# A change to a kernel

A Trainium2 kernel in raw Bass. Each change is traced through the code before it is run; then its result is given, and at the end why.

## The inputs

From the reference program:

~~~python
kernel_name = 'mk_vit_tower_postln_d2_tok_img1024_r4_d6d796'
~~~

The reference program's inputs, by name, type and shape:

~~~text
x: float32 [16, 96, 96, 3]
L0_tok_W_proj: float32 [256, 768]
L0_tok_b_proj: float32 [256]
L0_tok_pos_emb: float32 [36, 256]
L0_attn_Wq: float32 [256, 256]
L0_attn_Wk: float32 [64, 256]
L0_attn_Wv: float32 [64, 256]
L0_attn_W1: float32 [1024, 256]
L0_attn_W2: float32 [256, 1024]
L0_ffn_fast_b: float32 [16, 16]
L0_ffn_w_fc: float32 [1024, 256]
L0_ffn_w_proj: float32 [256, 1024]
L0_ffn_u: float32 [1024, 16]
L0_ffn_v: float32 [16, 256]
L0_ffn_gate: float32 []
L1_attn_Wqkv: float32 [256, 768]
L1_attn_Wout: float32 [256, 256]
L1_ffn_ln_w: float32 [256]
L1_ffn_ln_b: float32 [256]
L1_ffn_router_w: float32 [256, 8]
L1_ffn_gate_w: float32 [8, 256, 512]
L1_ffn_up_w: float32 [8, 256, 512]
L1_ffn_down_w: float32 [8, 512, 256]
L1_ffn_sh_gate: float32 [256, 512]
L1_ffn_sh_up: float32 [256, 512]
L1_ffn_sh_down: float32 [512, 256]
~~~

## The kernel

This version passes the check below. Parts that the changes do not touch are left out, as marked.

~~~python
from contextlib import ExitStack
import numpy as np
import concourse.bass as bass
from concourse import mybir
ALU = mybir.AluOpType
ACT = mybir.ActivationFunctionType
F32 = mybir.dt.float32
F32R = mybir.dt.float32r
BF16 = mybir.dt.bfloat16
I32 = mybir.dt.int32
AX = mybir.AxisListType
P = 128
IMAGES = 16
SEQ = 36
TOK = IMAGES * SEQ
HALF = TOK // 2
PAD = 608
D = 256
DC = D // P
PATCH = 768
PC = PATCH // P
HID = 1024
HC = HID // P
HD = 16
KVW = 4 * HD
RANK = 16
TILE = 96
NT = TOK // TILE
TH = NT // 2
EXPERTS = 8
INNER = 512
IC = INNER // P
# ... lines 33 to 35 left out
SLOTS = EXPERTS
STEPS = TOK // PART - 1
assert SLOTS * PART >= TOK - PART
SETS = 4
EPS = 1e-5
# ... lines 41 to 44 left out
CONST = {}
# ... lines 46 to 51 left out
def program(nc, patches, w_patch, patch_bias, pos, qkv0, w1, w2, w_fc, w_proj, u, v, fast_b, gate, qkv1, w_out,
            ln_w, ln_b, ln_w_row, ln_b_row, router, experts, shared, consts, out):
    ctx = ExitStack()
    with ctx:
        def sb(name, shape, dt=F32):
            return ctx.enter_context(nc.sbuf_tensor(name, shape, dt))
        def sem(name):
            return ctx.enter_context(nc.semaphore(name))
# ... lines 60 to 74 left out
        pat_sb = under(6, 0, PC, TOK)
# ... lines 76 to 80 left out
        w1_sb = nc.alloc_sbuf_tensor_at("w1_sb", [P, DC, HID], F32, offset=next_place())
# ... lines 82 to 90 left out
        wo_sb = sb("wo_sb", [P, DC, D])
# ... lines 92 to 100 left out
        osb = late[:, 1536:2560].rearrange("p (n r d) -> p n r d", n=2, r=2)
# ... lines 102 to 105 left out
        oT = sb("oT", [P, DC, TOK])
# ... lines 107 to 132 left out
        ident, ones = const("ident"), const("ones")
# ... lines 134 to 136 left out
        smax, srec = sm(32), sm(32)
# ... lines 138 to 140 left out
        mhalf, rstd2 = sm(NT), sm(TH)
# ... lines 142 to 146 left out
        yrow = late[:, NT * D:NT * D + SLOTS * D].rearrange("p (a b) -> p a b", a=SLOTS)
        empty = late[:, NT * D + NT * ROW:NT * D + NT * ROW + ROW]
        sflat = soft[:, :, :, :].rearrange("p a b c -> p (a b c)")
        slot_x = sflat[:, 0:SLOTS * ROW].rearrange("p (a b) -> p a b", a=SLOTS)
        xsT = sflat[:, SLOTS * ROW:SLOTS * ROW + 2 * DC * SLOT].rearrange("p (n c t) -> p n c t", n=2, c=DC)
        shmid = big[:, 0:IC * TOK].rearrange("p (a b) -> p a b", a=IC)
        _b = IC * TOK
        mids = big[:, _b:_b + 2 * INNER].rearrange("p (n a) -> p n a", n=2)
        hmT = oT[:, :, :].rearrange("p a b -> p (a b)")[:, 0:2 * INNER].rearrange("p (n c t) -> p n c t", n=2, c=IC)
        lg, gt8, ohot, tmp8 = sm(48), sm(48), sm(48), sm(48)
        half, q4, ratio, here1, here2, ids8 = sm(TH), sm(TH), sm(NT), sm(NT), sm(NT), sm(SLOTS)
# ... lines 158 to 160 left out
        eslot = sm(SLOTS)
        ystats, ymv, yrstd = sm(6), sm(2 * SLOTS), sm(SLOTS)
        posi = sb("posi", [P, NT], I32)
        eint = sb("eint", [P, SLOTS], I32)
        wk = sb("wk", [P, SLOTS * EXPERTS])
        yidx = sb("yidx", [P, SLOTS], I32)
        bidx = sb("bidx", [P, SLOTS], I32)
        ps = ctx.enter_context(nc.psum_tensor("ps", [P, 8, 512], F32))
# ... lines 169 to 175 stand in the diff
        dve_step = sem("dve_step")
        embedded = sem("embedded")
        h_ready = sem("h_ready")
        pads_zero = sem("pads_zero")
        qk_done = sem("qk_done")
        w_grouped = sem("w_grouped")
# ... lines 182 to 188 left out
        k_ready = sem("k_ready")
        k_ready2 = sem("k_ready2")
        s_done = sem("s_done")
        s_sub = sem("s_sub")
        s_exp = sem("s_exp")
        ring_full = sem("ring_full")
# ... lines 195 to 200 stand in the diff
        hi_ready = sem("hi_ready")
        sq_ready = sem("sq_ready")
        x_hi_ready = sem("x_hi_ready")
        x_lo_ready = sem("x_lo_ready")
        t_hi_ready = sem("t_hi_ready")
# ... lines 206 to 209 left out
        mid_ready = sem("mid_ready")
        down_done = sem("down_done")
# ... lines 212 to 241 left out
        slot_ld = [sem(f"slot_ld{s}") for s in range(SLOTS)]
        xs_done, xs_out = sem("xs_done"), sem("xs_out")
        gu_done, th_done, mids_ready = sem("gu_done"), sem("th_done"), sem("mids_ready")
        gated = sem("gated")
        hmT_done, hmT_out = sem("hmT_done"), sem("hmT_out")
        y_done, y_sum = sem("y_done"), sem("y_sum")
        y_var, y_rstd, y_fin = sem("y_var"), sem("y_rstd"), sem("y_fin")
        y_st = [sem(f"y_st{i}") for i in range(2)]
        base_out = sem("base_out")
        base_ld = [sem(f"base_ld{s}") for s in range(SLOTS)]
# ... lines 252 to 261 left out
        def model(n, H):
            return 4 + 2 * H if n < 2 else 6 * H
        def normed(n, H):
            return 4 + 2 * H if n < 2 else 2 + 2 * H
        def shared_bank(t):
            return (2, 4, 6, 3, 5, 7)[t]
        def up_bank(i, g):
            return (4 if i == 1 else 6 if i % 2 else 0) + g
        def third(H, m):
# ... lines 271 to 276 stand in the diff
            return 3 if n < 2 else 4
        def raw_at(n):
            return 3 * n if n < 2 else 6 + 4 * (n - 2)
        def raw_bank(n, i):
            return (5 + i) if n == 1 else i
# ... lines 282 to 285 left out
        ring = {}
        for _layer in range(2):
            _steps = [("v", _layer, _s) for _s in range(SETS if _layer else 1)]
            for _s in range(SETS):
                _n = SETS * _layer + _s
# ... lines 291 to 293 left out
            _steps.append(("o", SETS * _layer + SETS - 1))
            for _step in _steps:
                ring[_step] = len(ring)
        def ring_bank(*step):
            return 4 + ring[step] % 2
        def values_at(n):
            return ring[("v", n // SETS, n % SETS if n >= SETS else n // 2)] + 1
        def h_at(stage, H):
            return 4 * stage + 2 * H + 2
        @block.sync
        def _(sp):
            def half_images(H, j):
# ... lines 306 to 314 stand in the diff
            for j in range(3):
                half_images(1, j)
            sp.dma_start(cst[:], consts).then_inc(L["consts"], 16)
            for dst, src in ((u_sb[:], u), (v_sb[:], v), (fb_sb[:], fast_b),
                             (gate_sb[:], gate), (lnw[:], ln_w), (lnb[:], ln_b), (router_sb[:], router)):
                sp.dma_start(dst, src).then_inc(L["small"], 16)
            sp.dma_start(fc_nat, w_fc).then_inc(L["fc"], 16)
            sp.dma_start(w1_sb[:], w1).then_inc(L["w1"], 16)
            sp.wait_ge(o_done, SETS)
            sp.dma_start(w2_sb[:], w2).then_inc(L["w2"], 16)
            sp.dma_start(proj_nat, w_proj).then_inc(L["proj"], 16)
            sp.dma_start(qkv1_sb[:], qkv1).then_inc(L["qkv1"], 16)
            sp.dma_start(wo_sb[:], w_out).then_inc(L["wo"], 16)
            for e in (0, 1, None, 2, 6, 7, 3, 4, 5):
                if e is None:
                    sp.wait_ge(tern_done, 4)
                    sp.dma_start(sh[:], shared).then_inc(L["shared"], 16)
                    continue
                if e == 2:
                    sp.wait_ge(down_done, 8)
                if e == 3:
                    sp.wait_ge(o_done, 2 * SETS)
                sp.dma_start(ex[:, e * EW:(e + 1) * EW], experts[e]).then_inc(in_ex[e], 16)
            sp.wait_ge(zero_ready, 2)
            for s in range(SLOTS):
                sp.dma_start(slot_in[s * SLOT:(s + 1) * SLOT, :], empty).then_inc(slots_zero, 16)
            sp.wait_ge(scattered, 16 * NT)
            for s in range(SLOTS):
                sp.dma_start(slot_x[:, s, :], slot_in[s * SLOT:(s + 1) * SLOT, :]).then_inc(slot_ld[s], 16)
            for H in range(2):
                sp.wait_ge(base_ready, TH * H + TH)
                sp.dma_start(base_rows[H * HALF:(H + 1) * HALF, :].rearrange("(t p) d -> p t d", p=TILE),
                             tm[0:TILE, TH * H:TH * H + TH, :]).then_inc(base_out, 16)
            sp.wait_ge(y_st[0], 16 * (SLOTS // 2))
            sp.wait_ge(y_st[1], 16 * (SLOTS // 2))
        @block.gpsimd
        def _(pool):
# ... lines 352 to 355 left out
            nc.gpsimd.memset(mhalf, -0.5).then_inc(consts_set, 1)
# ... lines 357 to 364 left out
            pool.wait_ge(L["consts"], 16)
            nc.gpsimd.tensor_copy(mask_bf[:, 0:P], ident).then_inc(mask_ready, 1)
# ... lines 367 to 373 left out
            pool.wait_ge(o_done, SETS)
            nc.gpsimd.memset(fb4[:, :, :], 0.0).then_inc(fb_zero, 1)
            pool.wait_ge(fb_zero, 1)
            pool.wait_ge(L["small"], 16 * 7)
            nc.gpsimd.tensor_copy(fb4[:, :, 0:RANK],
                                  fb_sb[:, :].unsqueeze(1).to_broadcast([RANK, 4, RANK])).then_inc(fb_ready, 1)
# ... lines 380 to 382 left out
            for i in range(2 * HC):
                pool.wait_ge(relu_ready, i + 1)
                if i >= 4:
                    pool.wait_ge(mid_ready, 2 * HC + i - 3)
                nc.gpsimd.tensor_tensor(squares[:, i % 4, :], relus[:, i % 4, :], relus[:, i % 4, :],
                                        ALU.mult).then_inc(sq_ready, 1)
            rsqrt(2)
            pool.wait_ge(up_done, 4 * HC)
            pool.wait_ge(mid_ready, 4 * HC)
            nc.gpsimd.memset(vflat[:, 0:512], 0.0).then_inc(v_again, 1)
            pool.wait_ge(v_again, 1)
            for hh in range(2):
                nc.gpsimd.memset(v17[64 * hh:64 * hh + 64, 0, 0:2, hh:16:2, HD:HD + 1], 1.0).then_inc(v_ones, 1)
                pool.wait_ge(v_ones, hh + 3)
            rsqrt(3)
            pool.wait_ge(down_done, 8)
# ... lines 399 to 412 left out
            pool.wait_ge(o_done, 2 * SETS)
# ... lines 414 to 416 left out
            pool.wait_ge(ring_full, ring[("o", 2 * SETS - 1)] + 1)
# ... lines 418 to 422 left out
            pool.wait_ge(slots_zero, 16 * SLOTS)
# ... lines 424 to 431 left out
            pool.wait_ge(scattered, 16 * NT)
            pool.wait_ge(slots_zero, 16 * SLOTS)
            for s in range(SLOTS):
                pool.indirect_dma_start(yrow[:, s, :], None, base_rows,
                                        bass.IndirectOffsetOnAxis(ap=bidx[:, s:s + 1], axis=0)
# ... lines 437 to 443 stand in the diff
                                        yrow[:, s, :], None, bounds_check=TOK - 1,
                                        oob_is_err=False).then_inc(y_st[s % 2], 16)
        @block.scalar
        def _(act):
            def rope_in(layer, H):
                n = 2 * layer + H
                for i in range(chunks_of(n)):
                    act.wait_ge(qk_done, raw_at(n) + i + 1)
                    nc.scalar.activation(raws[H][:, i * HALF:(i + 1) * HALF], ps[:, raw_bank(n, i), 0:HALF], ACT.Copy,
                                         scale=0.25 if i < 2 else 1.0).then_inc(raw_out, 1)
            def v_in_grouped(H):
                if H == 0:
                    act.wait_ge(v_ones, 2)
                act.wait_ge(ring_full, ring[("v", 0, H)] + 1)
                for q in range(2):
                    for hh in range(2):
                        src = ps[64 * q:64 * q + SEQ, ring_bank("v", 0, H), 0:4 * KVW].rearrange("p (a c) -> p a c", c=HD)
                        dst = v17[64 * hh:64 * hh + SEQ, q, 4 * H:4 * H + 4, :, 0:HD].rearrange(
                            "p r (k b e) d -> p (r k) b e d", k=4, b=2)
                        last = nc.scalar.activation(dst[:, :, :, hh, :],
                                                    src.unsqueeze(2).to_broadcast([SEQ, 16, 2, HD]), ACT.Copy)
                last.then_inc(ring_free, 1)
            def v_in(s):
                if s == 0:
                    act.wait_ge(v_ones, 4)
                act.wait_ge(ring_full, ring[("v", 1, s)] + 1)
# ... lines 470 to 475 left out
                last.then_inc(ring_free, 1)
            def softmax_exp(n):
                for h in range(2):
                    act.wait_ge(s_sub, 2 * n + h + 1)
                    x = soft[:, n % 2, 16 * h:16 * h + 16, 0:SEQ]
                    nc.scalar.activation(x, x, ACT.Exp).then_inc(s_exp, 1)
            def weights_in(n):
                for r in range(4):
                    act.wait_ge(ring_full, ring[("p", n, r)] + 1)
# ... lines 485 to 487 left out
                    nc.scalar.activation(pT[:, 4 * r:4 * r + 4, :, :], src, ACT.Copy).then_inc(ring_free, 1)
            def heads_out(n):
                s = n % SETS
                act.wait_ge(ring_full, ring[("o", n)] + 1)
                nc.scalar.activation(oT[:, :, s * 4 * SEQ:(s + 1) * 4 * SEQ].rearrange("p c (b i) -> p c b i", i=SEQ),
                                     bank(ring_bank("o", n)).rearrange("p (c b i) -> p c b i", c=DC, b=4)[:, :, :, 0:SEQ],
                                     ACT.Copy).then_inc(ring_free, 1)
# ... lines 495 to 499 left out
            def first_tanh(i):
                act.wait_ge(up_done, i + 1)
# ... lines 502 to 537 left out
            for k in range(PC):
                act.dma_start(wp_sb[:, k, :], w_patch[:, k, :]).then_inc(L[f"wp{k}"], 16)
            act.dma_start(qkv0_sb, qkv0).then_inc(L["qkv0"], 16)
            act.wait_ge(L["qkv0"], 16)
            for i, at in enumerate((0, 32, D)):
                src = qkv0_sb[:, :, at - at % D:at - at % D + D].rearrange("p k (g h) -> p k g h", g=4)
                nc.scalar.activation(qk0_sb[:, :, i * P:(i + 1) * P].rearrange("p k (g h) -> p k g h", g=4),
                                     src[:, :, :, at % D:at % D + 32], ACT.Copy).then_inc(w_grouped, 1)
# ... lines 546 to 551 left out
            def ternary_out(r):
# ... lines 553 to 557 left out
                nc.scalar.activation(dst, bank(r % 4), ACT.Copy).then_inc(tern_out, 1)
            def x_high(H):
                for m in range(2):
                    act.wait_ge(fm_done, 2 * H + m + 1)
                    nc.scalar.activation(x_hi[:, m, cols(H)], ps[:, 4 + 2 * H + m, 0:HALF],
                                         ACT.Copy).then_inc(x_hi_ready, 1)
            for r in range(2):
                act.wait_ge(u_done, r + 1)
                nc.scalar.activation(uT[:, r * 512:(r + 1) * 512], bank(r), ACT.Copy).then_inc(u_out, 1)
# ... lines 567 to 571 left out
            def low_rank(H):
                act.wait_ge(t_done, 2 * H + 1)
                nc.scalar.activation(t1[:, cols(H)], ps[0:RANK, 4 + 2 * H, 0:HALF], ACT.Copy).then_inc(t1_ready, 1)
            def high_part(H):
                act.wait_ge(t_done, 2 * H + 2)
                nc.scalar.activation(t4[:, cols(H)], ps[:, 5 + 2 * H, 0:HALF], ACT.Copy).then_inc(t_hi_ready, 1)
# ... lines 578 to 580 left out
            for i in range(2 * HC):
                act.wait_ge(up_done, 2 * HC + i + 1)
# ... lines 583 to 595 left out
            def shared_tanh(i):
                act.wait_ge(up_done, 4 * HC + 2 * i + 1)
                nc.scalar.activation(shmid[:, i % IC, cols(i // IC)], ps[:, up_bank(i, 0), 0:HALF], ACT.Tanh,
                                     scale=0.5).then_inc(sh_act, 1)
            def experts_rows(pair):
                act.wait_ge(xe_done, pair + 1)
                for t in (2 * pair, 2 * pair + 1):
                    nc.scalar.activation(xe[0:TILE, t, 0:D], ps[0:TILE, xe_bank(t), (t % 2) * D:(t % 2) * D + D],
                                         ACT.Copy, scale=score[0:TILE, t:t + 1]).then_inc(xe_ready, 1)
# ... lines 605 to 611 left out
            for i in range(2, 2 * IC):
                shared_tanh(i)
            def tokens_out(s):
# ... lines 615 to 617 left out
                nc.scalar.activation(xsT[:, s % 2, :, :], bank(0)[:, 0:2 * SLOT].rearrange("p (c t) -> p c t", c=DC),
                                     ACT.Copy).then_inc(xs_out, 1)
            def gate_tanh(s):
                act.wait_ge(gu_done, s + 1)
                if s >= 2:
                    act.wait_ge(hmT_done, s - 1)
                nc.scalar.activation(mids[:, s % 2, :], bank(1 + 2 * (s % 2)), ACT.Tanh, scale=0.5).then_inc(th_done, 1)
            tokens_out(0)
# ... lines 626 to 636 stand in the diff
                    tokens_out(s + 2)
        @block.vector
        def _(dve):
            chain = [0]
            def link(ins):
                chain[0] += 1
                ins.then_inc(dve_step, 1)
                dve.wait_ge(dve_step, chain[0])
            V = nc.vector
            def embedding(H, m):
                dve.wait_ge(embedded, 2 * H + m + 1)
                V.scalar_tensor_tensor(
                    hT[:, m, cols(H)].rearrange("p (b t) -> p b t", t=SEQ),
                    ps[:, 4 + 2 * H + m, 0:HALF].rearrange("p (b t) -> p b t", t=SEQ), pbias[:, m:m + 1],
                    pos_sb[:, m, :].unsqueeze(1).to_broadcast([P, 8, SEQ]), ALU.add, ALU.add).then_inc(h_ready, 1)
            V.memset(blank[:], 0.0).then_inc(blank_zero, 1)
            dve.wait_ge(L["bias"], 32)
            embedding(0, 0)
            embedding(0, 1)
            def ternary_scale(nat, half, nhalf, scale, name):
                dve.wait_ge(L[name], 16)
                link(V.tensor_reduce(scale, nat, AX.X, ALU.add, apply_absolute_value=True))
                link(V.tensor_scalar(scale, scale, 1.0 / nat.shape[2], 1e-5, ALU.mult, ALU.max))
                V.tensor_scalar(half, scale, 0.5, None, ALU.mult)
                link(V.tensor_scalar(nhalf, scale, -0.5, None, ALU.mult))
            def ternary(nat, half, nhalf, b, scratch_read):
                n = nat.shape[2]
                at = (b % 2) * n if n < HID else 0
                scratch = below[:, at:at + n]
# ... lines 666 to 671 left out
            def rope_swap(n):
# ... lines 673 to 677 left out
                V.stream_shuffle(swp[:, 0:w], raws[n % 2][:, 0:w],
                                 [(i // HD) * HD + (i + HD // 2) % HD for i in range(32)]).then_inc(swapped, 1)
            def rope_sin(n):
                dve.wait_ge(swapped, n + 1)
                dve.wait_ge(L["consts"], 16)
                a = chunks_of(n) * 8
                s4 = swp[:, 0:a * SEQ].rearrange("p (a t) -> p a t", t=SEQ)
                V.tensor_tensor(s4, s4, const("sin").unsqueeze(1).to_broadcast([P, a, SEQ]),
                                ALU.mult).then_inc(sin_done, 1)
            def rope_cos(n):
                a = chunks_of(n) * 8
                r4 = raws[n % 2][:, 0:a * SEQ].rearrange("p (a t) -> p a t", t=SEQ)
                V.tensor_tensor(r4, r4, const("cos").unsqueeze(1).to_broadcast([P, a, SEQ]),
                                ALU.mult).then_inc(cos_done, 1)
            def rope_add(n):
# ... lines 693 to 697 left out
                V.tensor_tensor(k, k, swp[:, 2 * HALF:w], ALU.add).then_inc(k_roped, 1)
                if n == 2:
                    dve.wait_ge(down_done, 8)
                V.tensor_tensor(qT[:, :, cols(n % 2)], raw[:, 0:2 * HALF].rearrange("p (a t) -> p a t", a=2),
                                swp[:, 0:2 * HALF].rearrange("p (a t) -> p a t", a=2), ALU.add).then_inc(roped, 1)
                dve.wait_ge(k_roped, n + 1)
            def rope_k(layer, H):
                c = DC if layer else 1
                V.tensor_scalar(k2[:, 0:c, 0, cols(H)], keys(layer, H), const("odd")[:, 0:1], None,
                                ALU.mult).then_inc(k_ready, 1)
            def scores_max(n):
                dve.wait_ge(s_done, n + 1)
                link(V.tensor_reduce(smax.rearrange("p (g h) -> p g h", g=4),
                                     ps[:, 0:4, 0:8 * SEQ].rearrange("p g (h j) -> p g h j", j=SEQ), AX.X, ALU.max))
                if n >= 2:
                    dve.wait_ge(ring_full, ring[("p", n - 2, 3)] + 1)
                if n == 0:
                    dve.wait_ge(vb_zero, 2)
                for h in range(2):
                    part = slice(16 * h, 16 * h + 16)
                    V.tensor_tensor(soft[:, n % 2, part, 0:SEQ].rearrange("p (g h) j -> p g h j", g=2),
                                    ps[:, 2 * h:2 * h + 2, 0:8 * SEQ].rearrange("p g (h j) -> p g h j", j=SEQ),
                                    smax[:, part].rearrange("p (g h) -> p g h", g=2).unsqueeze(3).to_broadcast(
                                        [P, 2, 8, SEQ]), ALU.subtract).then_inc(s_sub, 1)
            def scores_norm(n):
                o17 = ps[:, 6:8, 0:16 * (HD + 1)].rearrange("p r (h d) -> p r h d", d=HD + 1)
                dve.wait_ge(o_done, n + 1)
# ... lines 725 to 733 stand in the diff
                rope_sin(n)
                if layer == 0:
                    embedding(1, 0)
                rope_cos(n)
                rope_add(n)
# ... lines 739 to 773 left out
            def first_gate(i):
                dve.wait_ge(up_act, i + 1)
                m = mid[:, i % HC, cols(i // HC)]
                V.scalar_tensor_tensor(m, m, 1.0, ps[:, i % 4, 0:HALF], ALU.add, ALU.mult).then_inc(mid_ready, 1)
            def residual(n, H, scale=None):
                for m in range(2):
                    dve.wait_ge(down_done, 4 * n + 2 * H + m + 1)
                    s = 1.0 if scale is None else scale(m)
                    V.scalar_tensor_tensor(xT[:, m, cols(H)], ps[:, model(n, H) + m, 0:HALF], s, hT[:, m, cols(H)],
                                           ALU.mult, ALU.add).then_inc(x_ready, 1)
            def moments(src, n, twice=False):
# ... lines 785 to 793 left out
                V.tensor_scalar(veps[0:TILE, :], mv[0:TILE, 1:2 * TH:2], EPS, None, ALU.add).then_inc(var_ready, 1)
# ... lines 795 to 812 left out
            def moments_twice(H):
# ... lines 814 to 821 left out
                V.scalar_tensor_tensor(q4[0:TILE, :], veps2[0:TILE, :], 4.0, veps[0:TILE, :], ALU.mult,
                                       ALU.mult).then_inc(q4_ready, 1)
            def norm_twice(H):
                dve.wait_ge(o_done, 2 * SETS)
# ... lines 826 to 830 left out
            def feature_major(n, H):
                for m in range(2):
                    dve.wait_ge(fm_done, 4 * n + 2 * H + m + 1)
                    V.tensor_copy(hT[:, m, cols(H)], ps[:, 4 + 2 * H + m, 0:HALF]).then_inc(h_ready, 1)
            def x_low(H):
                for m in range(2):
                    dve.wait_ge(x_hi_ready, 2 * H + m + 1)
                    V.tensor_tensor(x_lo[:, m, cols(H)], ps[:, 4 + 2 * H + m, 0:HALF],
                                    x_hi[:, m, cols(H)].bitcast(F32), ALU.subtract).then_inc(x_lo_ready, 1)
# ... lines 840 to 845 left out
            def square_low(i):
# ... lines 847 to 849 left out
                V.tensor_tensor(r_lo[r], squares[:, i % 4, :], r_hi[r].bitcast(F32),
                                ALU.subtract).then_inc(mid_ready, 1)
            attention(0)
            dve.wait_ge(L["small"], 16 * 7)
# ... lines 854 to 865 left out
            whole = u_sb[:, :, :].unsqueeze(2).to_broadcast(B4)
            u_hi, u_lo = u4[:, :, 0:2, 0:RANK].bitcast(F32R), u4[:, :, 2:4, 0:RANK].bitcast(F32R)
            link(V.tensor_copy(u_hi, whole))
            V.tensor_tensor(u_lo, whole, u4[:, :, 0:2, 0:RANK], ALU.subtract).then_inc(u_ready, 1)
# ... lines 870 to 892 left out
            def shared_gate(i):
# ... lines 894 to 896 left out
                dve.wait_ge(up_done, 4 * HC + 2 * i + 2)
                V.scalar_tensor_tensor(m, m, 0.5, ps[:, up_bank(i, 1), 0:HALF], ALU.mult,
                                       ALU.mult).then_inc(mid_ready, 1)
            def experts_input(H):
                for m in range(2):
                    dve.wait_ge(fm_done, 8 + 2 * H + m + 1)
                    V.tensor_scalar(hT[:, m, cols(H)], ps[:, third(H, m), 0:HALF], lnw[:, m:m + 1],
                                    lnb[:, m:m + 1], ALU.mult, ALU.add).then_inc(h_ready, 1)
# ... lines 905 to 928 left out
            V.tensor_scalar(score[0:TILE, :], score[0:TILE, :], 1.0, 0.5, ALU.add, ALU.mult).then_inc(score_ready, 1)
# ... lines 930 to 954 left out
            link(V.scalar_tensor_tensor(first[0:TILE, :], npart[0:TILE, :], 1.0, first[0:TILE, :], ALU.min, ALU.mult))
            V.tensor_tensor(posi[0:TILE, :], posf[0:TILE, :], first[0:TILE, :], ALU.add).then_inc(pos_ready, 1)
            link(V.tensor_tensor(send, sstart, nslot, ALU.add))
            ws = wk[:, :].rearrange("p (s e) -> p s e", e=EXPERTS)
            link(V.tensor_tensor(ws, const("slot").unsqueeze(2).to_broadcast([P, SLOTS, EXPERTS]),
                                 send.unsqueeze(1).to_broadcast([P, SLOTS, EXPERTS]), ALU.is_ge))
            link(V.tensor_reduce(eslot, ws, AX.X, ALU.add))
            V.tensor_scalar(eint[:, :], eslot, float(EXPERTS - 1), None, ALU.min).then_inc(pos_ready, 1)
            for i in range(2, 2 * IC):
                shared_gate(i)
            def base(t):
                dve.wait_ge(shdown_done, t + 1)
                V.scalar_tensor_tensor(tm[0:TILE, t, :], xn[0:TILE, t, :], ratio[0:TILE, t:t + 1],
                                       ps[0:TILE, shared_bank(t), 0:D], ALU.mult, ALU.add).then_inc(base_ready, 1)
# ... lines 969 to 971 left out
            def slot_rows():
                for s in range(SLOTS):
                    dve.wait_ge(slot_ld[s], 16)
                back = slot_x[:, :, D:ROW].rearrange("p s o -> p (s o)")
                link(V.scalar_tensor_tensor(ids8, back, float(TOK), const("slot"), ALU.is_ge, ALU.mult))
                V.tensor_scalar(bidx[:, :], back, float(TOK - 1), None, ALU.min)
                V.scalar_tensor_tensor(yidx[:, :], ids8, float(SLOT), back, ALU.mult,
                                       ALU.add).then_inc(yidx_ready, 1)
            def slot_norm(s):
                y = yrow[:, s, :]
                dve.wait_ge(base_ld[s], 16)
                dve.wait_ge(y_done, s + 1)
# ... lines 984 to 992 stand in the diff
            slot_rows()
# ... lines 994 to 1002 stand in the diff
        @block.tensor
        def _(pe):
# ... lines 1005 to 1011 stand in the diff
                    last.then_inc(embedded, 1)
            def keep_warm(n, into):
# ... lines 1014 to 1020 stand in the diff
            for k in range(2):
                embed(1, 0, k)
            def second_half():
                for k in range(2, PC):
                    embed(1, 0, k)
                for k in range(PC):
                    embed(1, 1, k)
            def projections(layer, H, w, stage):
# ... lines 1029 to 1034 left out
                for i in range(chunks_of(n)):
                    for k in range(DC):
                        last = mm(ps[:, raw_bank(n, i), 0:HALF], w[:, k, i * P:(i + 1) * P], hT[:, k, cols(H)],
                                  start=(k == 0), stop=(k == DC - 1))
                    last.then_inc(qk_done, 1)
            def grouped_values(w, H):
                into = ring_place("v", 0, H)
                for b in range(8 * H, 8 * H + 8):
                    at = (b // 2 - 4 * H) * KVW
                    for k in range(DC):
                        last = mm(ps[64 * (b % 2):64 * (b % 2) + SEQ, into, at:at + KVW],
# ... lines 1046 to 1048 left out
            def ring_place(*step):
                if ring[step] >= 2:
                    pe.wait_ge(ring_free, ring[step] - 1)
                return ring_bank(*step)
            def set_values(s):
                into = ring_place("v", 1, s)
                for r in range(2):
                    for q in range(2):
                        b = 4 * s + 2 * r + q
                        for k in range(DC):
                            last = mm(ps[64 * q:64 * q + SEQ, into, r * D:(r + 1) * D],
                                      hT[:, k, SEQ * b:SEQ * b + SEQ], qkv1_sb[:, k, 2 * D:3 * D],
                                      start=(k == 0), stop=(k == DC - 1))
# ... lines 1062 to 1070 stand in the diff
                    for c in range(DC):
                        for q in range(2):
                            b = 4 * s + 2 * r + q
                            at = (2 * r + c) * 2 * SEQ
                            for g in range(4):
                                rows = slice(32 * g, 32 * g + 32)
                                last = mm(ps[64 * q:64 * q + SEQ, g, at:at + 2 * SEQ],
                                          qT[rows, c, SEQ * b:SEQ * b + SEQ],
                                          k2[rows, c if n >= SETS else 0, :, SEQ * b:SEQ * b + SEQ],
                                          start=False, stop=(r == 1 and c == 1))
                last.then_inc(s_done, 1)
            def weights(n):
                for r in range(4):
                    into = bank(ring_place("p", n, r))
                    pe.wait_ge(s_exp, 2 * n + 1 + r // 2)
                    for j in range(4):
                        t = 4 * r + j
                        last = tr(into[:, j * P:(j + 1) * P],
                                  soft[:, n % 2, 2 * t:2 * t + 2, :].rearrange("p a b -> p (a b)"), ident)
# ... lines 1090 to 1102 stand in the diff
                                at = (2 * t + q) * SEQ
                                last = mm(ps[64 * q:64 * q + 64, 6 + r, h * (HD + 1):(h + 2) * (HD + 1)],
                                          pflat[:, at:at + 64], v17[:, q, 2 * s + r, h:h + 2, :],
# ... lines 1106 to 1114 stand in the diff
                last.then_inc(ring_full, 1)
            def attention(layer, w, stage, between, before_last, in_last=None):
                n0 = SETS * layer
                projections(layer, 0, w, stage)
                if layer == 0:
                    grouped_values(qkv0_sb, 0)
# ... lines 1121 to 1161 left out
            def down(n, H, w, src, depth, wait, chunks=(0, 1)):
                for m in chunks:
                    for k in range(depth):
                        if m == 0:
                            wait(k)
                        last = mm(ps[:, model(n, H) + m, 0:HALF], w[:, k, m * P:(m + 1) * P], src[:, k, cols(H)],
                                  start=(k == 0), stop=(k == depth - 1))
                    last.then_inc(down_done, 1)
            def token_major(n, H):
                pe.wait_ge(x_ready, 4 * n + 2 * H + 2)
                for t in range(TH):
                    for m in range(2):
                        at = (t % 2) * D + m * P
                        last = tr(ps[0:TILE, model(n, H) + t // 2, at:at + P],
                                  xT[:, m, H * HALF + t * TILE:H * HALF + (t + 1) * TILE], ident)
                last.then_inc(tm_done, 1)
            def back(n, H, src):
                for m in range(2):
                    for t in range(TH):
                        last = tr(ps[:, third(H, m) if n == 2 else normed(n, H) + m, t * TILE:(t + 1) * TILE],
                                  src[0:TILE, TH * H + t, m * P:(m + 1) * P], ident[0:TILE, 0:TILE])
                    last.then_inc(fm_done, 1)
            pe.wait_ge(L["qkv0"], 16)
            def first_up(i):
                H, m = i // HC, i % HC
                if i >= 4:
                    pe.wait_ge(mid_ready, i - 3)
                for k in range(DC):
                    last = mm(ps[:, i % 4, 0:HALF], w1_sb[:, k, m * P:(m + 1) * P], oT[:, k, cols(H)],
                              start=(k == 0), stop=(k == DC - 1))
                last.then_inc(up_done, 1)
            def first_chunks():
                pe.wait_ge(L["w1"], 16)
                pe.wait_ge(ring_free, ring[("o", 1)] + 1)
                pe.wait_ge(s_sub, 2 * SETS)
                for i in range(4):
                    first_up(i)
            attention(0, qk0_sb, 0, second_half, first_chunks)
# ... lines 1200 to 1207 stand in the diff
            down(0, 1, w2_sb, mid, HC, lambda k: pe.wait_ge(mid_ready, HC + k + 1), chunks=(0,))
            token_major(0, 0)
            down(0, 1, w2_sb, mid, HC, lambda k: None, chunks=(1,))
            pe.wait_ge(u_ready, 1)
            for r in range(2):
                for j in range(4):
                    last = tr(bank(r)[:, j * P:(j + 1) * P], u4[:, 4 * r + j, :, :].rearrange("p g r -> p (g r)"),
                              ident)
                last.then_inc(u_done, 1)
            def transpose_ternary(r):
# ... lines 1218 to 1222 left out
                for j in range(4):
# ... lines 1224 to 1229 left out
                    last = tr(ps[:, r % 4, j * P:(j + 1) * P], src, ident)
# ... lines 1231 to 1260 left out
            def u_part(i):
                m, H = i % HC, i // HC
                pe.wait_ge(t_lo_ready, 2 * H + 2)
                mm(ps[:, i % 4, 0:HALF], uT[:, m * P:(m + 1) * P], t4[:, cols(H)], start=False,
                   stop=True).then_inc(up_done, 1)
            def down_part(H, k):
                pe.wait_ge(mid_ready, (2 + H) * HC + k + 1)
                for m in range(DC):
# ... lines 1269 to 1271 left out
                    if k == HC - 1:
                        last.then_inc(down_done, 1)
# ... lines 1274 to 1306 left out
            pe.wait_ge(L["qkv1"], 16)
            def first_half_out():
                pe.wait_ge(L["wo"], 16)
                pe.wait_ge(ring_free, ring[("o", SETS + 1)] + 1)
                pe.wait_ge(s_sub, 4 * SETS)
# ... lines 1312 to 1319 stand in the diff
            def shared_up(i):
                H, m = i // IC, i % IC
                pe.wait_ge(h_ready, h_at(3, H))
                if i >= 2:
                    pe.wait_ge(mid_ready, 4 * HC + i - 1)
                for g, at in ((0, GATE0), (1, UP0)):
                    for k in range(DC):
                        last = mm(ps[:, up_bank(i, g), 0:HALF],
                                  sh[:, at + k * INNER + m * P:at + k * INNER + (m + 1) * P], hT[:, k, cols(H)],
                                  start=(k == 0), stop=(k == DC - 1))
                    last.then_inc(up_done, 1)
            def shared_down(t):
                for k in range(IC):
                    last = mm(ps[0:TILE, shared_bank(t), 0:D], shmid[:, k, t * TILE:(t + 1) * TILE],
                              sh[:, DOWN0 + k * D:DOWN0 + (k + 1) * D], start=(k == 0), stop=(k == IC - 1))
                last.then_inc(shdown_done, 1)
            def route(H):
                pe.wait_ge(h_ready, h_at(3, H))
                for t in range(TH * H, TH * H + TH):
                    for k in range(DC):
                        last = mm(ps[0:TILE, 3, t * EXPERTS:(t + 1) * EXPERTS], hT[:, k, t * TILE:(t + 1) * TILE],
                                  router_sb[:, k, :], start=(k == 0), stop=(k == DC - 1))
                last.then_inc(route_done, 1)
            def rows_back(pair):
                for t in (2 * pair, 2 * pair + 1):
                    for m in range(DC):
                        at = (t % 2) * D + m * P
                        last = tr(ps[0:TILE, xe_bank(t), at:at + P], hT[:, m, t * TILE:(t + 1) * TILE], ident)
                last.then_inc(xe_done, 1)
            route(0)
            pe.wait_ge(L["shared"], 16)
# ... lines 1351 to 1357 left out
            pe.wait_ge(mid_ready, 4 * HC + 2)
# ... lines 1359 to 1372 left out
            pe.wait_ge(mid_ready, 4 * HC + IC)
# ... lines 1374 to 1376 left out
            pe.wait_ge(mid_ready, 4 * HC + 2 * IC)
# ... lines 1378 to 1381 left out
            expert = [None] * SLOTS
            def slot_tokens(s):
                pe.wait_ge(slot_ld[s], 16)
                if s:
                    pe.wait_ge(xs_out, s)
                for c in range(DC):
                    last = tr(bank(0)[:, c * P:(c + 1) * P], slot_x[:, s, c * P:(c + 1) * P], ident)
                last.then_inc(xs_done, 1)
            def slot_up(s, part):
                steps = [(g, at, k) for g, at in ((0, GATE0), (1, UP0)) for k in range(DC)]
                if part == 0:
                    expert[s] = pe.value_load(eint[0:1, s:s + 1], min_val=0, max_val=EXPERTS - 1)
                    pe.wait_ge(xs_out, s + 1)
                    if s >= 2:
                        pe.wait_ge(mids_ready, s - 1)
# ... lines 1397 to 1399 left out
                for g, at, k in steps:
                    into, begin = bank(1 + 2 * (s % 2) + g), at + k * INNER
                    mm(into[0:PART, :], xsT[:, s % 2, k, 0:PART], ex[:, bass.ds(expert[s] * EW + begin, INNER)],
                       start=(k == 0), stop=(k == DC - 1))
                    last = mm(into[PART:SLOT, :], xsT[:, s % 2, k, PART:SLOT],
                              ex[:, s * EW + begin:s * EW + begin + INNER], start=(k == 0), stop=(k == DC - 1))
# ... lines 1406 to 1422 stand in the diff
                    last = mm(bank(6)[PART:SLOT, 0:D], hmT[:, s % 2, k, PART:SLOT],
                              ex[:, s * EW + begin:s * EW + begin + D], start=(k == 0), stop=(k == IC - 1))
                last.then_inc(y_done, 1)
# ... lines 1426 to 1435 stand in the diff
                slot_middle(s)
                if s + 1 < SLOTS:
                    slot_up(s + 1, 1)
                if s + 2 < SLOTS:
                    slot_tokens(s + 2)
# ... lines 1441 to 1443 left out
def constants():
    c = np.zeros((P, CONSTS), np.float32)
    def put(name, a):
        at, n = CONST[name]
        c[:, at:at + n] = a
    p = np.arange(P)[:, None]
    freq = (np.float32(1.0) / np.float32(10000.0) ** (np.arange(0, HD, 2, dtype=np.float32) / np.float32(HD)))
    ang = np.arange(SEQ, dtype=np.float32)[None, :] * freq[p[:, 0] % (HD // 2)][:, None]
    put("ident", np.eye(P))
    put("cos", np.cos(ang))
    put("sin", np.sin(ang) * np.where(p % HD < HD // 2, -1.0, 1.0))
    put("odd", (p // HD % 2 == np.arange(2)[None, :]))
# ... lines 1456 to 1460 left out
    put("slot", np.arange(SLOTS)[None, :])
# ... lines 1462 to 1473 left out
        return np.repeat(a(w).reshape(4, HD, D), 4, axis=0).reshape(D, D).T
# ... lines 1475 to 1513 left out
~~~

## The check

Each version is built for the chip and then run in the instruction-level simulator with its race detector on. The run must end, and the outputs must be finite and agree with the reference within bounds. A version can fail by a data race, a semaphore race, a deadlock, NaN or inf, wrong values, a read of memory that it has not written, or a refusal by the build. The simulator fills memory that was never written with NaN and refuses most reads of bytes that still belong to an earlier tile. The race detector takes semaphore waits and drains, with what follows from them, as order. Queue order serves between TensorE's matmuls and transposes, except in the row-tile case below; on another engine it does not order a compute instruction's write after an earlier compute instruction's read, whatever the distance. It also counts as data races, when nothing orders them, two engines on one PSUM bank and 32-partition quadrant, reads included; two matmuls from different row tiles of one tiling mode into one bank and quadrant; and two Pool instructions in which different Q7 cores both read or both write the same 16 partitions, the cores being counted from each operand's start partition. A wait on an engine's compute instruction covers its earlier compute instructions. Most reads of SBUF or PSUM bytes last written under another tensor's name are refused, padding included.

## Change 1, to the kernel above

~~~diff
--- before.py
+++ after.py
@@ -169,7 +169,7 @@
         def bank(i):
             return ps[:, i, :]
         L = {n: sem("in_" + n) for n in (
-            "patches0", "patches1", "patches2", "patches3", "patches4", "patches5", "patches6", "wp0", "wp1", "wp2",
+            "patches0", "patches1", "patches2", "patches3", "patches4", "patches5", "wp0", "wp1", "wp2",
             "wp3", "wp4", "wp5", "bias", "small", "consts", "qkv0",
             "w1", "w2", "fc", "proj", "qkv1", "wo", "shared")}
         in_ex = [sem(f"in_ex{e}") for e in range(EXPERTS)]
@@ -195,6 +195,7 @@
         ring_free = sem("ring_free")
         o_done = sem("o_done")
         o_norm = sem("o_norm")
+        o_half = sem("o_half")
         up_done = sem("up_done")
         up_act = sem("up_act")
         relu_ready = sem("relu_ready")
@@ -271,6 +272,10 @@
             return 2 + m if H == 0 else (2, 6)[m]
         def xe_bank(t):
             return (2, 4, 3)[t // 2]
+        def halves(s):
+            return 2 if s == SLOTS - 1 else 1
+        def middle_bank(part):
+            return 0 if part else 5
         def cols(H):
             return slice(H * HALF, (H + 1) * HALF)
         def chunks_of(n):
@@ -306,9 +311,7 @@
                 sp.dma_start(pat_sb[:, 2 * j:2 * j + 2, cols(H)],
                              patches[2 * j:2 * j + 2, :, cols(H)].rearrange("k p t -> p k t")
                              ).then_inc(L[f"patches{3 * H + j}"], 16)
-            for c in range(2):
-                sp.dma_start(pat_sb[:, c, cols(0)], patches[c, :, cols(0)]).then_inc(L["patches6" if c else "patches0"], 16)
-            for j in range(1, 3):
+            for j in range(3):
                 half_images(0, j)
             sp.dma_start(pbias[:], patch_bias).then_inc(L["bias"], 16)
             sp.dma_start(pos_sb[:], pos).then_inc(L["bias"], 16)
@@ -437,7 +440,7 @@
                                         ).then_inc(base_ld[s], 16)
             for s in range(SLOTS):
                 pool.wait_ge(y_var, s + 1)
-                nc.gpsimd.tensor_tensor(yrstd[:, s:s + 1], ymv[:, 2 * s + 1:2 * s + 2], mhalf[:, 0:1],
+                nc.gpsimd.scalar_tensor_tensor(yrstd[:, s:s + 1], ymv[:, 2 * s + 1:2 * s + 2], EPS, mhalf[:, 0:1], ALU.add,
                                         ALU.pow).then_inc(y_rstd, 1)
                 pool.wait_ge(y_fin, s + 1)
                 pool.indirect_dma_start(out, bass.IndirectOffsetOnAxis(ap=yidx[:, s:s + 1], axis=0),
@@ -626,11 +629,14 @@
             gate_tanh(0)
             tokens_out(1)
             for s in range(SLOTS):
-                act.wait_ge(hmT_done, s + 1)
                 if s >= 2:
                     act.wait_ge(y_done, s - 1)
-                nc.scalar.activation(hmT[:, s % 2, :, :], bank(5).rearrange("p (c t) -> p c t", c=IC),
-                                     ACT.Copy).then_inc(hmT_out, 1)
+                n = IC // halves(s)
+                for part in range(halves(s)):
+                    act.wait_ge(hmT_done, s + part + 1)
+                    nc.scalar.activation(hmT[:, s % 2, part * n:(part + 1) * n, :],
+                                         bank(middle_bank(part))[:, 0:n * P].rearrange("p (c t) -> p c t", c=n),
+                                         ACT.Copy).then_inc(hmT_out, 1)
                 if s + 1 < SLOTS:
                     gate_tanh(s + 1)
                 if s + 2 < SLOTS:
@@ -725,9 +731,13 @@
                 link(V.reciprocal(srec.rearrange("p (r h) -> p r h", r=2).unsqueeze(3), o17[:, :, :, HD:HD + 1]))
                 if n >= 2:
                     dve.wait_ge(ring_full, ring[("o", n - 2)] + 1)
-                V.tensor_tensor(osb[:, n % 2, :, :].rearrange("p r (h d) -> p r h d", d=HD), o17[:, :, :, 0:HD],
-                                srec.rearrange("p (r h) -> p r h", r=2).unsqueeze(3).to_broadcast([P, 2, 16, HD]),
-                                ALU.mult).then_inc(o_norm, 1)
+                whole = srec.rearrange("p (r h) -> p r h", r=2).unsqueeze(3).to_broadcast([P, 2, 16, HD])
+                into = osb[:, n % 2, :, :].rearrange("p r (h d) -> p r h d", d=HD)
+                if n == 2 * SETS - 1:
+                    V.tensor_tensor(into[:, 0], o17[:, 0, :, 0:HD], whole[:, 0], ALU.mult).then_inc(o_half, 1)
+                    V.tensor_tensor(into[:, 1], o17[:, 1, :, 0:HD], whole[:, 1], ALU.mult).then_inc(o_norm, 1)
+                else:
+                    V.tensor_tensor(into, o17[:, :, :, 0:HD], whole, ALU.mult).then_inc(o_norm, 1)
             def attention(layer):
                 n, n0 = 2 * layer, SETS * layer
                 rope_swap(n)
@@ -984,9 +994,7 @@
                 V.tensor_tensor(y, bank(6)[:, 0:D], y, ALU.add).then_inc(y_sum, 1)
                 dve.wait_ge(y_sum, s + 1)
                 link(V.bn_stats(ystats, y))
-                link(V.bn_aggr(ymv[:, 2 * s:2 * s + 2], ystats))
-                var = ymv[:, 2 * s + 1:2 * s + 2]
-                V.tensor_scalar(var, var, EPS, None, ALU.add).then_inc(y_var, 1)
+                V.bn_aggr(ymv[:, 2 * s:2 * s + 2], ystats).then_inc(y_var, 1)
                 dve.wait_ge(y_rstd, s + 1)
                 V.tensor_scalar(y, y, ymv[:, 2 * s:2 * s + 1], yrstd[:, s:s + 1], ALU.subtract,
                                 ALU.mult).then_inc(y_fin, 1)
@@ -994,9 +1002,13 @@
             for s in range(SLOTS):
                 dve.wait_ge(th_done, s + 1)
                 h = mids[:, s % 2, :]
-                V.scalar_tensor_tensor(h, h, 1.0, bank(1 + 2 * (s % 2)), ALU.add, ALU.mult).then_inc(gated, 1)
-                dve.wait_ge(gated, s + 1)
-                V.scalar_tensor_tensor(h, h, 0.5, bank(2 + 2 * (s % 2)), ALU.mult, ALU.mult).then_inc(mids_ready, 1)
+                for part in range(halves(s)):
+                    at = slice(part * INNER // halves(s), (part + 1) * INNER // halves(s))
+                    V.scalar_tensor_tensor(h[:, at], h[:, at], 1.0, bank(1 + 2 * (s % 2))[:, at], ALU.add,
+                                           ALU.mult).then_inc(gated, 1)
+                    dve.wait_ge(gated, s + part + 1)
+                    V.scalar_tensor_tensor(h[:, at], h[:, at], 0.5, bank(2 + 2 * (s % 2))[:, at], ALU.mult,
+                                           ALU.mult).then_inc(mids_ready, 1)
                 if s:
                     slot_norm(s - 1)
             slot_norm(SLOTS - 1)
@@ -1005,7 +1017,7 @@
             mm, tr = nc.tensor.matmul, nc.tensor.transpose
             def embed(H, m, k):
                 pe.wait_ge(L[f"wp{k}"], 16)
-                pe.wait_ge(L["patches6" if H == 0 and k == 1 else f"patches{3 * H + k // 2}"], 16)
+                pe.wait_ge(L[f"patches{3 * H + k // 2}"], 16)
                 last = mm(ps[:, 4 + 2 * H + m, 0:HALF], wp_sb[:, k, m * P:(m + 1) * P], pat_sb[:, k, cols(H)],
                           start=(k == 0), stop=(k == PC - 1))
                 if k == PC - 1:
@@ -1014,7 +1026,7 @@
                 for j in range(n):
                     mm(bank(into), blank[:, 0:P], blank[:], start=True, stop=True)
             pe.wait_ge(blank_zero, 1)
-            keep_warm(7, 0)
+            keep_warm(8, 0)
             for k in range(PC):
                 for m in range(DC):
                     embed(0, m, k)
@@ -1062,9 +1074,9 @@
                 last.then_inc(ring_full, 1)
             def scores(n):
                 s = n % SETS
-                if n % SETS:
-                    pe.wait_ge(s_sub, 2 * n)
                 for g in range(4):
+                    if n % SETS and g % 2 == 0:
+                        pe.wait_ge(s_sub, 2 * n - 1 + g // 2)
                     mm(ps[:, g, 0:8 * SEQ], mask_bf[:, 0:P],
                        mask_bf[:, P:P + SEQ].unsqueeze(1).to_broadcast([P, 8, SEQ]), start=True, stop=False)
                 for r in range(2):
@@ -1090,13 +1102,13 @@
                     last.then_inc(ring_full, 1)
             def values(n):
                 s = n % SETS
-                pe.wait_ge(ring_free, max(ring[("p", n, 3)] + 1, values_at(n)))
                 pe.wait_ge(p_pad, 1)
                 if n:
                     pe.wait_ge(o_norm, n)
-                for r in range(2):
-                    for c in range(DC):
-                        for g in range(4):
+                for g in range(4):
+                    pe.wait_ge(ring_free, max(ring[("p", n, g)] + 1, values_at(n)))
+                    for r in range(2):
+                        for c in range(DC):
                             t = 4 * g + 2 * r + c
                             h = 8 * c + 2 * g if n >= SETS else 4 * g + 2 * c
                             for q in range(2):
@@ -1106,9 +1118,12 @@
                                           start=True, stop=True)
                 last.then_inc(o_done, 1)
             def heads(n):
-                pe.wait_ge(o_norm, n + 1)
                 into = bank(ring_place("o", n))
                 for r in range(2):
+                    if n == 2 * SETS - 1 and r == 0:
+                        pe.wait_ge(o_half, 1)
+                    else:
+                        pe.wait_ge(o_norm, n + 1)
                     for c in range(DC):
                         at = c * 2 * P + r * P
                         last = tr(into[:, at:at + P], osb[:, n % 2, r, c * P:(c + 1) * P], ident)
@@ -1200,8 +1215,16 @@
             for i in range(4, HC):
                 first_up(i)
             heads(SETS - 1)
-            pe.wait_ge(ring_free, ring[("o", SETS - 1)] + 1)
-            for i in range(HC, 2 * HC):
+            pe.wait_ge(mid_ready, HC - 2)
+            for s in range(2, SETS):
+                pe.wait_ge(ring_free, ring[("o", s)] + 1)
+                for m in range(2):
+                    for k in range(DC):
+                        last = mm(ps[:, m, (s - 2) * 4 * SEQ:(s - 1) * 4 * SEQ], w1_sb[:, k, m * P:(m + 1) * P],
+                                  oT[:, k, s * 4 * SEQ:(s + 1) * 4 * SEQ], start=(k == 0), stop=(k == DC - 1))
+                    if s == SETS - 1:
+                        last.then_inc(up_done, 1)
+            for i in range(HC + 2, 2 * HC):
                 first_up(i)
             pe.wait_ge(L["w2"], 16)
             down(0, 0, w2_sb, mid, HC, lambda k: pe.wait_ge(mid_ready, k + 1))
@@ -1312,8 +1335,15 @@
                 down(2, 0, wo_sb, oT, DC, lambda k: None)
             attention(1, qkv1_sb, 2, second_half_back, first_half_out, lambda: token_major(2, 0))
             heads(2 * SETS - 1)
-            pe.wait_ge(ring_free, ring[("o", 2 * SETS - 1)] + 1)
-            down(2, 1, wo_sb, oT, DC, lambda k: None)
+            for s in range(2, SETS):
+                pe.wait_ge(ring_free, ring[("o", SETS + s)] + 1)
+                of = slice((s - 2) * 4 * SEQ, (s - 1) * 4 * SEQ)
+                for m in range(DC):
+                    for k in range(DC):
+                        last = mm(ps[:, model(2, 1) + m, of], wo_sb[:, k, m * P:(m + 1) * P],
+                                  oT[:, k, s * 4 * SEQ:(s + 1) * 4 * SEQ], start=(k == 0), stop=(k == DC - 1))
+                    if s == SETS - 1:
+                        last.then_inc(down_done, 1)
             pe.wait_ge(xn_ready, 1)
             back(2, 0, xn)
             token_major(2, 1)
@@ -1406,17 +1436,21 @@
                 if part:
                     last.then_inc(gu_done, 1)
             def slot_middle(s):
-                pe.wait_ge(mids_ready, s + 1)
                 if s:
                     pe.wait_ge(hmT_out, s)
-                for c in range(IC):
-                    last = tr(bank(5)[:, c * P:(c + 1) * P], mids[:, s % 2, c * P:(c + 1) * P], ident)
-                last.then_inc(hmT_done, 1)
+                n = IC // halves(s)
+                for part in range(halves(s)):
+                    pe.wait_ge(mids_ready, s + part + 1)
+                    for c in range(n):
+                        at = (part * n + c) * P
+                        last = tr(bank(middle_bank(part))[:, c * P:(c + 1) * P], mids[:, s % 2, at:at + P], ident)
+                    last.then_inc(hmT_done, 1)
             def slot_down(s):
-                pe.wait_ge(hmT_out, s + 1)
                 if s:
                     pe.wait_ge(y_sum, s)
                 for k in range(IC):
+                    if k % (IC // halves(s)) == 0:
+                        pe.wait_ge(hmT_out, s + 1 + k // (IC // halves(s)))
                     begin = DOWN0 + k * D
                     mm(bank(6)[0:PART, 0:D], hmT[:, s % 2, k, 0:PART], ex[:, bass.ds(expert[s] * EW + begin, D)],
                        start=(k == 0), stop=(k == IC - 1))
@@ -1426,10 +1460,10 @@
             slot_tokens(0)
             shared_down(NT - 1)
             pe.wait_ge(base_ready, NT - 2)
+            slot_tokens(1)
             slot_up(0, 0)
             slot_up(0, 1)
             pe.wait_ge(base_ready, NT)
-            slot_tokens(1)
             for s in range(SLOTS):
                 if s + 1 < SLOTS:
                     slot_up(s + 1, 0)
~~~

### Trace

1. The hunks in order.
- `L`: "patches6" goes.
- New semaphore `o_half`.
- New `halves(s)` (2 for s = 7, else 1) and `middle_bank` (5, then 0).
- sync: `half_images(0, j)` for j = 0..2.
- Pool: `yrstd` by `scalar_tensor_tensor` with EPS.
- ACT: `hmT` copied in parts, semaphores `hmT_done`, `hmT_out`.
- DVE `scores_norm`: n = 7 is split by r over `o_half`, `o_norm`.
- `slot_norm`: EPS add removed, `bn_aggr` raises `y_var`.
- DVE slot loop in parts (`gated`, `mids_ready`).
- PE: `embed` wait; `keep_warm(8, 0)`; `scores` waits `s_sub` per bank pair.
- PE: `values` is g-outermost with a `ring_free` wait per g; `heads` waits per r.
- PE: `first_up(8)` and `first_up(9)` cut by set in banks 0, 1; `down(2, 1)` cut by set in banks 6, 7.
- PE: `slot_middle`, `slot_down` in parts; `slot_tokens(1)` moved earlier.

2. Patches. `half_images(H, j)` raises `patches{3 * H + j}`, so H = 0 gives 0, 1, 2. `embed(0, m, k)` waits `patches{k // 2}`; k = 1 uses patches0, whose DMA covers chunks 0 and 1. H = 1 gives 3, 4, 5 as before. Each semaphore receives one DMA and is waited for the full 16. One extra blank matmul in bank 0 is on the same queue as the others. Closed.

3. `scores`. For n = 1, g = 0 waits `s_sub` 1 and g = 2 waits 2. `scores_max(0)` raises 1 after the subtract that reads banks 0:2, and 2 after the one reading banks 2:4; the max over all four banks is linked before both. For n = 7 the values are 13 and 14. Banks 0, 1 are written while DVE may read 2, 3: different banks. The data matmuls follow all four mask matmuls. Closed.

4. `values`, ring waits. Group g uses t = 4g + 2r + c, so t runs over 4g..4g+3. `weights_in(n)` with r = g writes `pT[:, 4 * r:4 * r + 4, :, :]` and raises `ring_free`. The wait `ring[("p", n, g)] + 1` covers exactly the copy of group g. Is that all a matmul of group g reads?

5. The stationary operand is `pflat[:, at:at + 64]` with `at = (2 * t + q) * SEQ`. The block of one (t, q) has 36 columns, but 64 are read, so each matmul reads 28 columns of the following block. For g = 0, t = 3, q = 1: at = 252, columns 252..315; group 0 ends at 4 · 72 = 288, so 288..315 belong to group 1. For g = 1, t = 7: at = 540, reads up to 603; group 2 begins at 576. For g = 2, t = 11: at = 828, reads up to 891; group 3 begins at 864. For g = 3, t = 15: at = 1116, reads up to 1179, past 1152, which fits the `p_pad` wait. The old code waited for `("p", n, 3)` before any of them.

6. Could another wait cover these columns? `weights(n)` calls `ring_place("p", n, 3)`, which waits `ring[step] - 1`. With the four p steps adjacent, that means p step 1 is freed, so group 1's copy is complete before `values(n)`, and the over-read of g = 0 is ordered. Group 2 could be covered if an "o" step followed the p steps and was placed before `values(n)`: its `ring_place` waits until the step two before is freed, which is p step 2. That would order g = 1's over-read.

7. Group 3 then remains. For g = 2 the wait is `ring[("p", n, 2)] + 1`, or `values_at(n)` if larger. In layer 1 the four "v" steps are put in `_steps` before the sets, so `values_at` is smaller than any p position. The copy of group 3 raises `ring_free` to `ring[("p", n, 3)] + 1`, which `values(n)` awaits only at g = 3. `o_norm` ≥ n concerns set n - 1 and `p_pad` the tail. `s_sub` waits depend on DVE subtracts, which for set n + 1 wait for `s_done` and, of the p steps, only for one of set n - 1. Part of `attention` is left out (lines 1121 to 1161), but no printed wait orders ACT's write of `pT[:, 12:16]` for set n before this read.

8. The operands in numbers, n = 7, g = 2, r = 1, c = 1, q = 1: PE reads `pflat` columns 828..891 over the partitions; ACT's `weights_in(7)`, r = 3, writes columns 864..1151. Columns 864..891 are common, and PE reads them possibly during ACT's activation. The surplus output rows 36..63 are never used as tokens, so values would be unharmed, yet the access is a read of SBUF bytes being written by another engine. The engines are ordered only by semaphores, as the Trainium skill's architecture overview says. This is a finding: a data race on SBUF.

9. `heads`. For n = 7, r = 0 waits `o_half` 1, raised after `into[:, 0]`; r = 1 waits `o_norm` 8. `ring_place` comes first and needs only an earlier free. Closed.

10. `first_up` replacement. Chunks 8 and 9 go to banks 0 and 1; the old wait for i = 9 was `mid_ready` 6, and HC - 2 = 6. Sets 2 and 3 write columns 0..143 and 144..287, each a finished group, so the second start flag harms no open sum. `up_done` rises twice, at s = 3. `oT` columns s · 144 follow `ring_free` of ("o", s). Closed. In `down(2, 1)` banks 6, 7 are rewritten after `heads(7)` waited `o_norm` 8; `down_done` rises twice. Closed.

11. Slot loop. For s = 7, `gated`, `mids_ready`, `hmT_done` and `hmT_out` each end at 9. DVE waits `gated` 8, 9; PE waits `mids_ready` 8, 9; ACT waits `hmT_done` 8, 9; `slot_down` waits `hmT_out` 8 at k = 0 and 9 at k = 2. Bank 0 for part 1 was last read by `tokens_out(7)`, covered by `xs_out` 8 in `slot_up(7, 0)`. `slot_tokens(1)` waits `xs_out` 1, raised by `tokens_out(0)`, which needs only `slot_tokens(0)`: no cycle, and bank 0 is no `shared_bank`. Closed.

12. Norm. Pool computes (var + EPS) ^ -0.5 in the argument order used on DVE elsewhere, all in SBUF. `y_var` comes from `bn_aggr`; DVE then waits `y_rstd`, which follows it, before reading the mean or reusing `ystats`. The `link` chain counts itself. The Trainium skill does not say whether Pool takes this instruction; nothing printed refuses it.

13. The counts and bank reuse hold. The finding is the narrowed `ring_free` wait in `values`: 64-column reads reach 28 columns into the next group's copy, unordered at least for g = 2. The forecast is a data race between PE and ACT on `pT`.

Verdict before the run: it fails with a data race (chance of passing: 8 in 100).

### Result

The version was refused by the build.

~~~text
ValueError: I-287: Engine Pool is invalid for TensorScalarPtr instruction. Must be DVE. A scalar_tensor_tensor runs only on the Vector engine (DVE), and the compiler refuses the program. Use nc.vector.scalar_tensor_tensor
  line 1545, in kernel: program(nc, *args)
  line 353, in program: @block.gpsimd
  line 443, in _: nc.gpsimd.scalar_tensor_tensor(yrstd[:, s:s + 1], ymv[:, 2 * s + 1:2 * s + 2], EPS, mhalf[:, 0:1], ALU.add,
~~~

## Trying a fix

The message says that a scalar_tensor_tensor, built as TensorScalarPtr, runs only on DVE. The change put it on Pool at line 443, so that Pool would add EPS before the power; step 12 left this open. It is the only such Pool call printed. The repair must supply var + EPS by a legal instruction before the power: DVE's tensor_scalar is restored, linked behind bn_aggr and raising y_var, and Pool's two-input tensor_tensor with mhalf returns. The checks behind the refusal would next meet the race of steps 5 to 8: a matmul of group g reads up to 288g + 316, which is 28 columns past 288(g + 1), yet waits only for the copy of group g. Each group therefore waits for the copy of group min(g + 1, 3).

~~~diff
--- before.py
+++ after.py
@@ -441,5 +441,5 @@
             for s in range(SLOTS):
                 pool.wait_ge(y_var, s + 1)
-                nc.gpsimd.scalar_tensor_tensor(yrstd[:, s:s + 1], ymv[:, 2 * s + 1:2 * s + 2], EPS, mhalf[:, 0:1], ALU.add,
+                nc.gpsimd.tensor_tensor(yrstd[:, s:s + 1], ymv[:, 2 * s + 1:2 * s + 2], mhalf[:, 0:1],
                                         ALU.pow).then_inc(y_rstd, 1)
                 pool.wait_ge(y_fin, s + 1)
@@ -995,5 +995,7 @@
                 dve.wait_ge(y_sum, s + 1)
                 link(V.bn_stats(ystats, y))
-                V.bn_aggr(ymv[:, 2 * s:2 * s + 2], ystats).then_inc(y_var, 1)
+                link(V.bn_aggr(ymv[:, 2 * s:2 * s + 2], ystats))
+                var = ymv[:, 2 * s + 1:2 * s + 2]
+                V.tensor_scalar(var, var, EPS, None, ALU.add).then_inc(y_var, 1)
                 dve.wait_ge(y_rstd, s + 1)
                 V.tensor_scalar(y, y, ymv[:, 2 * s:2 * s + 1], yrstd[:, s:s + 1], ALU.subtract,
@@ -1107,5 +1109,5 @@
                     pe.wait_ge(o_norm, n)
                 for g in range(4):
-                    pe.wait_ge(ring_free, max(ring[("p", n, g)] + 1, values_at(n)))
+                    pe.wait_ge(ring_free, max(ring[("p", n, min(g + 1, 3))] + 1, values_at(n)))
                     for r in range(2):
                         for c in range(DC):
~~~

The Pool and DVE lines return to the forms that built and passed, and y_var still rises once per slot. Group g now waits for every column that it reads, and the largest wait equals the old one, so no cycle is added. The refusal hid every simulator check, so a fault in the split slot 7, the per-set matmuls or the left-out lines may still appear; the recounted steps 9 to 11 hold. Chance of passing: 83 in 100.

The patched version passed the check.

The run confirms that the patched version builds and passes the check; it was not run on a chip. The patch cures the refusal. It gives up the move of the EPS add from DVE to Pool. No run tested the `ring_free` hunk alone, so "would next meet the race" is not proven. That hunk makes each whole group wait, though only the matmul with t = 4g + 3, q = 1 reads past its group; the wait could stand before that matmul.

## Why change 1 failed

The deciding rule comes from the message: the build accepts this instruction on DVE alone, whatever its shapes, semaphores and schedule. Before the change the rule was kept, because DVE added EPS with `V.tensor_scalar` and Pool did only the power with `nc.gpsimd.tensor_tensor` and `ALU.pow`, which the build accepts there.

On a chip. The build refuses this version, so no program exists and nothing reaches a chip.

The trace in hindsight. Step 12 reached the right line and left the legality of the instruction on Pool open, but its remark that nothing printed refuses it gave no ground for permission. In the printed code every other `scalar_tensor_tensor` is issued through `V`, while the printed compute instructions on Pool are `memset`, `tensor_copy` and `tensor_tensor`. The edit was thus the first printed use of that instruction on Pool. That was a reason to rank the open question first, since a build refusal comes before any check of the schedule.

The arithmetic of steps 5 to 8 recounts correctly, and no printed wait orders the read of g = 2 after the copy of group 3. The race was not shown by a run, because the build stopped first and the patched version waits for the copy of group g + 1 before group g. Step 13 ranked this race without weighing a refusal against it, so the verdict was right that the version fails but named a fault other than the reported one.

To carry over. When a change gives an engine an instruction that it did not issue before, by a move or by fusing two operations, check that the build allows it on that engine before tracing any order. A `scalar_tensor_tensor` is accepted only on the Vector engine, though a `tensor_tensor` with `ALU.pow` is accepted on Pool.
